# A change to a kernel

A Trainium2 kernel in raw Bass. Each change is traced through the code before it is run; then its result is given, and at the end why.

## The inputs

From the reference program:

~~~python
kernel_name = 'mk_seq_postln_d1_jaxref_r8_f4a712'
_drawn_inputs = setup_inputs
def setup_inputs(seed: int=0):
    np.random.seed(seed)
    _w = jnp.asarray
    def _L0_attn_setup():
        import jax, jax.numpy as jnp
        import numpy as np
        B, T, DM = (2, 256, 128)
        DH = 128
        NH = DM // DH
        ROTARY_BASE = 10000.0
        def fractional_rope(x, base):
            dh = x.shape[-1]
            rot, skip = jnp.split(x, 2, axis=-1)
            width = rot.shape[-1]
            half = width // 2
            t = rot.shape[-2]
            positions = jnp.arange(t)[:, None]
            dims = jnp.arange(half)
            ang_freqs = jnp.power(base, -dims / half)[None, :]
            radians = positions * ang_freqs
            cos = jnp.cos(radians).astype(x.dtype)
            sin = jnp.sin(radians).astype(x.dtype)
            even, odd = jnp.split(rot, 2, axis=-1)
            r_even = even * cos - odd * sin
            r_odd = even * sin + odd * cos
            return jnp.concatenate([r_even, r_odd, skip], axis=-1)
        key = jax.random.key(seed)
        ks = jax.random.split(key, 5)
        scale = (1.0 / DM) ** 0.5
        x = jax.random.normal(ks[0], (B, T, DM), dtype=jnp.float32)
        wq = jax.random.normal(ks[1], (NH, DM, DH), dtype=jnp.float32) * scale
        wk = jax.random.normal(ks[2], (NH, DM, DH), dtype=jnp.float32) * scale
        wv = jax.random.normal(ks[3], (NH, DM, DH), dtype=jnp.float32) * scale
        wo = jax.random.normal(ks[4], (NH * DH, DM), dtype=jnp.float32) * (1.0 / (NH * DH)) ** 0.5
        return {'x': x, 'wq': wq, 'wk': wk, 'wv': wv, 'wo': wo}
    _L0_attn_in = _L0_attn_setup()
    def _L0_ffn_setup():
        import jax, jax.numpy as jnp
        import numpy as np
        def _binarize(w):
            alpha = jax.lax.stop_gradient(jnp.mean(jnp.abs(w), axis=1, keepdims=True))
            bw = alpha * jnp.sign(w)
            return w + jax.lax.stop_gradient(bw - w)
        key = jax.random.key(seed)
        k1, k2, k3, k4, k5 = jax.random.split(key, 5)
        D, H = (128, 512)
        x = jax.random.normal(k1, (64, 196, D), dtype=jnp.float32)
        w1 = jax.random.normal(k2, (H, D), dtype=jnp.float32) * 0.02
        b1 = jax.random.normal(k3, (H,), dtype=jnp.float32) * 0.02
        w2 = jax.random.normal(k4, (D, H), dtype=jnp.float32) * 0.02
        b2 = jax.random.normal(k5, (D,), dtype=jnp.float32) * 0.02
        return {'x': x, 'w1': w1, 'b1': b1, 'w2': w2, 'b2': b2}
    _L0_ffn_in = _L0_ffn_setup()
    _d = {'L0_attn_x': _L0_attn_in['x'], 'L0_attn_wq': _L0_attn_in['wq'], 'L0_attn_wk': _L0_attn_in['wk'], 'L0_attn_wv': _L0_attn_in['wv'], 'L0_attn_wo': _L0_attn_in['wo'], 'L0_ffn_w1': _L0_ffn_in['w1'], 'L0_ffn_b1': _L0_ffn_in['b1'], 'L0_ffn_w2': _L0_ffn_in['w2'], 'L0_ffn_b2': _L0_ffn_in['b2']}
    _x0 = _d['L0_attn_x']
    _d['L0_attn_x'] = jax.random.normal(jax.random.fold_in(jax.random.key(seed), 1), (8, 1024, 128), dtype=_x0.dtype)
    del _x0
    return _d
def setup_inputs(seed=0):
    import zlib
    import numpy as np
    out = dict(_drawn_inputs(seed))
    spreads = {}
    factors = {'L0_attn_wq': 6.157, 'L0_attn_wk': 6.087, 'L0_ffn_b1': 8.0, 'L0_ffn_b2': 2.786}
    for name, (base, spread) in spreads.items():
        noise = np.random.default_rng([zlib.crc32(name.encode()), seed]).standard_normal(out[name].shape)
        drawn = base * np.exp(spread * noise) if base else spread * noise
        out[name] = jnp.asarray(drawn.astype(out[name].dtype))
    for name, factor in factors.items():
        out[name] = (out[name] * factor).astype(out[name].dtype)
    return out
~~~

## The kernel

This version passes the check below. Parts that the changes do not touch are left out, as marked.

~~~python
import numpy as np
import concourse.bass as bass
from concourse import mybir
from contextlib import ExitStack
F32 = mybir.dt.float32
F32R = mybir.dt.float32r
BF16 = mybir.dt.bfloat16
ALU = mybir.AluOpType
ACT = mybir.ActivationFunctionType
AX = mybir.AxisListType
LN_EPS = 1e-5
MASKED = -1e30
def attention_ffn_kernel(nc, x, wq, wk, wv, wo, w1, b1, w2, b2, cos_t, sin_t, out):
    B, T, D = x.shape
    H = w1.shape[0]
    P = 128
    NT = T // P
    NF = H // P
    BANK = 512
    TG = BANK // P
    NG = NT // TG
    ROT = D // 2
    BLK = 32
    NB = P // BLK
    QK = 2 * D
    GROUPS = (range(0, 4), range(4, NT))
    SPOT = {r: (g, rows[-1] - r) for g, rows in enumerate(GROUPS) for r in rows}
    SQUARES = [TG * rows[-1] + 1 for rows in GROUPS]
    GROUP_IN = 16 * NB * NB
    LN_STEPS = 8
    LN2_STEPS = 9
    LAST = B - 1
    LATE = GROUPS[1]
    SHARED = (LAST - 2, LAST - 1)
    BY_PE = {rc: n + 1 for n, rc in enumerate((r, c) for c in (0, LAST) for r in LATE)}
    ctx = ExitStack()
    with ctx:
        def sb(name, shape, dt=F32):
            return ctx.enter_context(nc.sbuf_tensor(name, shape, dt))
        def sem(name):
            return ctx.enter_context(nc.semaphore(name))
        ident = sb("ident", [P, P])
# ... lines 43 to 45 left out
        sin_sb = sb("sin_sb", [P, NT, ROT])
# ... lines 47 to 57 left out
        xT = sb("xT", [P, T])
        xT_hi = sb("xT_hi", [P, T], F32R)
        xT_lo = sb("xT_lo", [P, T], F32R)
# ... lines 61 to 65 left out
        xa = [sb(f"xa{i}", [P, NT, D]) for i in range(2)]
# ... lines 67 to 93 left out
        pairs = [ctx.enter_context(nc.psum_tensor(f"pair{i}", [P, 2 * BANK], F32)) for i in range(3)]
        banks = [ctx.enter_context(nc.psum_tensor(f"bank{i}", [P, BANK], F32)) for i in range(2)]
        pair_of, bank_of = {}, {}
        s_wvo_in, s_wq_in, s_wk_in, s_table_in, s_ffn_in = (
            sem(n) for n in ("s_wvo_in", "s_wq_in", "s_wk_in", "s_table_in", "s_ffn_in"))
        s_bias_in = sem("s_bias_in")
        s_xq_in = sem("s_xq_in")
        s_x0_in = [sem(f"s_x0_in{h}") for h in range(NG)]
        s_xa_in, s_stored = ([sem(f"{n}{i}") for i in range(2)] for n in ("s_xa_in", "s_stored"))
# ... lines 103 to 107 left out
        def sems(name, n):
            return [sem(f"{name}{i}") for i in range(n)]
        s_qk, s_qkT, s_score, s_px, s_attn = (
            sems("s_qk", NG), sems("s_qkT", 4), sems("s_score", NT), sems("s_px", NT), sems("s_attn", NG))
        s_x1T, s_up, s_down, s_yTok = sems("s_x1T", NG), sems("s_up", NF), sems("s_down", NG), sems("s_yTok", NG)
        s_xT_hi, s_tok, s_qkT_hi, s_exp, s_pxT = (
            sems("s_xT_hi", NG), sems("s_tok", NG), sems("s_qkT_hi", 4), sems("s_exp", NT), sems("s_pxT", NG))
        s_x1T_hi, s_gelu, s_hid_hi, s_yT = sems("s_x1T_hi", NG), sems("s_gelu", NF), sems("s_hid_hi", NF), sems("s_yT", NG)
        s_xT, s_rot_mul, s_qkT_lo, s_max, s_turned = (
            sems("s_xT", NG), sems("s_rot_mul", NG), sems("s_qkT_lo", 4), sems("s_max", NT), sems("s_turned", NT))
        s_rinv, s_res1, s_stat1, s_x1, s_x1T_lo = (
            sems("s_rinv", NG), sems("s_res1", NT), sems("s_stat1", NG), sems("s_x1", NG), sems("s_x1T_lo", NG))
# ... lines 120 to 124 left out
        s_xT_lo, s_rot_add, s_hid_lo, s_ln1, s_ln2 = (
            sems("s_xT_lo", NG), sems("s_rot_add", NG), sems("s_hid_lo", NF), sems("s_ln1", NG), sem("s_ln2"))
        def half(h):
            return slice(h * BANK, (h + 1) * BANK)
        def tiles(h):
            return range(TG * h, TG * (h + 1))
        def by_squares(r, c):
            return sum((r, i) not in BY_PE for i in range(c + 1))
        def carried(g, c):
            return (16 * NB if g == 0 else GROUP_IN) * by_squares(GROUPS[g][-1], c)
        def squares(r, first, last):
            return slice(SPOT[r][1] + TG * first, SPOT[r][1] + TG * last + 1, TG)
        def columns(r):
            first = BANK - (r + 1) * P // 2 if r == TG else 0
            return first, first + (r + 1) * P
        def live(c):
            return 0 <= c < B
        def tokens_of(c):
            return x[c].rearrange("(n p) d -> p n d", p=P)
        low_dram = nc.dram_tensor("low_squares", (P, NB, SQUARES[0], BLK), F32, kind="Internal").ap()
        block = ctx.enter_context(nc.Block())
        @block.sync
        def _(sp):
            def stripe(c, n):
                return (xq[n * BLK:(n + 1) * BLK, :].rearrange("j (m i) -> j m i", i=BLK),
                        x[c].rearrange("(m j) d -> j m d", j=BLK)[:, :, n * BLK:(n + 1) * BLK])
            sp.dma_start(xa[0][:, 0:TG, :], tokens_of(0)[:, 0:TG, :]).then_inc(s_x0_in[0], 16)
            sp.dma_start(w_raw[:, D:2 * D], wk[0]).then_inc(s_wk_in, 16)
            for n in range(NB):
                sp.dma_start(*stripe(1, n)).then_inc(s_xq_in, 16)
            sp.dma_start(wv_sb, wv[0]).then_inc(s_wvo_in, 16)
            sp.dma_start(wo_sb, wo).then_inc(s_wvo_in, 16)
            sp.dma_start(w1_sb, w1.rearrange("(p f) d -> p f d", f=NF)).then_inc(s_ffn_in, 16)
            sp.dma_start(w2_sb, w2).then_inc(s_ffn_in, 16)
            sp.dma_start(b1_sb[:, :], b1.rearrange("(p f) -> p f", f=NF)).then_inc(s_bias_in, 16)
            sp.dma_start(b2_sb[:, :], b2.rearrange("(p a) -> p a", a=1)).then_inc(s_bias_in, 16)
            def stripes(c):
                for h in range(NG):
                    sp.wait_ge(s_xT[h], c)
                for n in range(NB):
                    sp.dma_start(*stripe(c, n)).then_inc(s_xq_in, 16)
            def tokens(c):
                if c > 1:
                    sp.wait_ge(s_res1[NT - 1], c - 1)
                sp.dma_start(xa[c % 2][:, :, :], tokens_of(c)).then_inc(s_xa_in[c % 2], 16)
            def carry(g, c):
                if by_squares(GROUPS[g][-1], c) == 1:
                    sp.wait_ge(s_const, 5 + 4)
                sp.wait_ge(s_turned[GROUPS[g][-1]], by_squares(GROUPS[g][-1], c))
                if c > 0:
                    sp.wait_ge(s_px[GROUPS[g][-1]], c)
                for n in range(NB):
                    for k in range(NB):
                        sp.dma_start(probT[g][k * BLK:(k + 1) * BLK, n, :, :],
                                     turned[g][n * BLK:(n + 1) * BLK, k, :, :]).then_inc(s_probT_in[g], 16)
            def low_out(c):
                if c == 0:
                    sp.wait_ge(s_const, 5 + 4)
                else:
                    sp.wait_ge(s_probT_in[0], carried(0, c - 1))
                sp.wait_ge(s_turned[GROUPS[0][-1]], c + 1)
                sp.dma_start(low_dram, turned[0][:, :, :, :]).then_inc(s_low_out, 16)
            def low_in(c):
                sp.wait_ge(s_low_out, 16 * (c + 1))
                if c > 0:
                    sp.wait_ge(s_px[GROUPS[0][-1]], c)
                blocks = low_dram.rearrange("(n j) k m i -> k j n (m i)", j=BLK)
                for k in range(NB):
                    sp.dma_start(probT[0][k * BLK:(k + 1) * BLK, :, :, :].rearrange("j n m i -> j n (m i)"), blocks[k]
                                 ).then_inc(s_probT_in[0], 16)
            def store(c):
                sp.wait_ge(s_y, c + 1)
                if c in SHARED:
                    sp.wait_ge(s_y_pool, 1 + SHARED.index(c))
                sp.dma_start(out[c].rearrange("(n p) d -> p n d", p=P), res2[c % 2][:, :, :]).then_inc(s_stored[c % 2], 16)
            def store_half(h, c):
                sp.wait_ge(s_y_act, h + 1)
                sp.wait_ge(s_y_dve, h + 1)
                ts = slice(TG * h, TG * (h + 1))
                sp.dma_start(out[c].rearrange("(n p) d -> p n d", p=P)[:, ts, :], res2[c % 2][:, ts, :]
                             ).then_inc(s_stored[c % 2], 16)
            stripes(2)
            low_out(0)
            low_in(0)
            stripes(3)
            tokens(1)
            stripes(B - 4)
            low_out(1)
            low_in(1)
            carry(1, 1)
            tokens(2)
            stripes(B - 3)
            low_out(2)
            low_in(2)
            carry(1, 2)
            stripes(B - 2)
            tokens(3)
            low_out(3)
            low_in(3)
# ... lines 224 to 252 left out
        def _(pool):
            pool.memset(ident[:, :], 0.0).then_inc(s_const, 1)
            pool.wait_ge(s_const, 1)
            pool.affine_select(out=ident[:, :], in_=ident[:, :], compare_op=ALU.not_equal, fill=1.0,
# ... lines 257 to 267 left out
                def after(n):
                    pool.wait_ge(done, before + n)
# ... lines 270 to 277 left out
                pool.tensor_scalar(part, m2, 1.0 / D, LN_EPS, ALU.mult, ALU.add).then_inc(done, 1)
                after(4)
                pool.tensor_tensor(square, semi, semi, ALU.mult).then_inc(done, 1)
                after(6)
                pool.tensor_tensor(part, part, square, ALU.add).then_inc(done, 1)
                after(7)
                pool.tensor_tensor(rstd, part, minus_half[:, ts], ALU.pow).then_inc(done, 1)
            def xT_low(h, c):
                pool.wait_ge(s_xT_hi[h], c + 1)
                if c > 0:
                    pool.wait_ge(s_qk[h], c)
                pool.tensor_tensor(xT_lo[:, half(h)], xT[:, half(h)], xT_hi[:, half(h)].bitcast(F32),
                                   ALU.subtract).then_inc(s_xT_lo[h], 1)
            def rotation_sum(h, c):
                pool.wait_ge(s_rot_mul[h], c + 1)
                if c > 0:
                    pool.wait_ge(s_qkT[2 * h + 1], c)
                four = tok[:, TG * h:TG * (h + 1), :].rearrange("p n (j d) -> p n j d", d=D)
                pool.tensor_tensor(four[:, :, :, 0:ROT], rot_cos[:, h, :, :, :], rot_sin[:, h, :, :, :],
                                   ALU.add).then_inc(s_rot_add[h], 1)
            def first_factors(h, c):
                pool.wait_ge(s_stat1[h], c + 1)
                norm_factors(stat1, ln1, slice(TG * h, TG * (h + 1)), s_ln1[h], LN_STEPS * c, 1.0)
            def second_factors(c):
                pool.wait_ge(s_stat2[0], c + 1)
                pool.wait_ge(s_stat2[1], c + 1)
                if c > 0:
                    pool.wait_ge(s_y, c)
                norm_factors(stat2, ln2, slice(0, NT), s_ln2, LN2_STEPS * c, -1.0)
                pool.wait_ge(s_ln2, LN2_STEPS * c + LN_STEPS)
                pool.tensor_tensor(ln2[:, 6, :], ln2[:, 2, :], ln2[:, 7, :], ALU.mult).then_inc(s_ln2, 1)
            def first_rstd(h, c):
                ts = slice(TG * h, TG * (h + 1))
                pool.wait_ge(s_ln1[h], LN_STEPS * c + 3)
                pool.tensor_tensor(ln1[:, 7, ts], ln1[:, 5, ts], minus_half[:, ts], ALU.pow).then_inc(s_ln1[h], 1)
            def second_rstd(h, c):
                ts = slice(TG * h, TG * (h + 1))
                pool.wait_ge(s_ln2_end[h], 3)
                pool.tensor_tensor(ln2[:, 7, ts], ln2[:, 5, ts], minus_half[:, ts], ALU.pow).then_inc(s_ln2_end[h], 1)
                pool.wait_ge(s_ln2_end[h], 4)
                pool.tensor_tensor(ln2[:, 6, ts], ln2[:, 4, ts], ln2[:, 7, ts], ALU.mult).then_inc(s_ln2_end[h], 1)
            def second_norm(t, c):
                if t == TG:
                    pool.wait_ge(s_ln2, LN2_STEPS * (c + 1))
                ins = pool.tensor_scalar(res2[c % 2][:, t, :], res2[c % 2][:, t, :], ln2[:, 7, t:t + 1], ln2[:, 6, t:t + 1],
                                         ALU.mult, ALU.add)
                if t == NT - 1:
                    ins.then_inc(s_y_pool, 1)
            def hidden_low(j, c):
                pool.wait_ge(s_hid_hi[j], c + 1)
                if c > 0:
                    pool.wait_ge(s_down[NG - 1], c)
                pool.tensor_tensor(hid_lo[:, j, :], hid[:, j, :], hid_hi[:, j, :].bitcast(F32),
                                   ALU.subtract).then_inc(s_hid_lo[j], 1)
            xT_low(0, 1)
            xT_low(1, 1)
            rotation_sum(0, 1)
            rotation_sum(1, 1)
            xT_low(0, 2)
            xT_low(1, 2)
            rotation_sum(0, 2)
            xT_low(0, 3)
            xT_low(1, 3)
            first_factors(0, 0)
            rotation_sum(1, 2)
# ... lines 343 to 421 left out
        def _(pe):
            def keep_warm(n):
                for _ in range(n):
                    pe.matmul(pairs[2][:, 0:BANK], warm[:, 0:P], warm[:, :], start=True, stop=True)
            pe.wait_ge(s_warm, 1)
            keep_warm(8)
            pe.wait_ge(s_const, 2)
            def wait_freed(task, i, c):
                if task == "score":
                    pe.wait_ge(s_exp[i], c + 1)
                if task == "x0T":
                    pe.wait_ge(s_xT_lo[i], 1)
                if task == "wvo":
                    pe.wait_ge(s_prep, 2)
                if task == "qk":
                    pe.wait_ge(s_tok[i], c + 1)
                if task == "up":
                    pe.wait_ge(s_gelu[i], c + 1)
                if task == "up_half":
                    h, q = divmod(i, 2)
                    for j in (2 * q, 2 * q + 1):
                        pe.wait_ge(s_hid_lo[j], c + 1 + h)
                if task == "rowT":
                    pe.wait_ge(s_rowT_act, BY_PE[i, c])
                    pe.wait_ge(s_rowT_dve, BY_PE[i, c])
                if task == "px":
                    pe.wait_ge(s_pxT[i], c + 1)
                if task == "attn":
                    pe.wait_ge(s_res1[TG * i + TG - 1], c + 1)
                if task == "down":
                    pe.wait_ge(s_yT[i], c + 1)
# ... lines 453 to 458 left out
                if task == "yTok":
                    pe.wait_ge(s_res2[i], c + 1)
            def next_pair(*task):
                pair_of[task] = pairs[len(pair_of) % len(pairs)]
                if len(pair_of) > len(pairs):
                    wait_freed(*list(pair_of)[-1 - len(pairs)])
                return pair_of[task]
            def next_bank(*task):
                bank_of[task] = banks[len(bank_of) % len(banks)]
                if len(bank_of) > len(banks):
                    wait_freed(*list(bank_of)[-1 - len(banks)])
                return bank_of[task]
            def turn_x0(h):
                pe.wait_ge(s_x0_in[h], 16)
                dst = next_bank("x0T", h, 0)
                for t in range(TG):
                    ins = pe.transpose(dst[:, t * P:(t + 1) * P], xa[0][:, TG * h + t, :], ident[:, :])
                ins.then_inc(s_xT[h], 1)
            def setup_turn_wv():
                pe.wait_ge(s_wvo_in, 32)
                pe.transpose(next_bank("wvo", 0, 0)[:, 0:P], wv_sb, ident[:, :]).then_inc(s_prep_pe, 1)
            def setup_wvo():
                pe.wait_ge(s_prep, 1)
                pe.matmul(bank_of["wvo", 0, 0][:, P:P + D], wvT, wo_sb, start=True, stop=True).then_inc(s_prep_pe, 1)
            def fill(n):
                if len(pair_of) >= len(pairs):
                    wait_freed(*list(pair_of)[-len(pairs)])
                for _ in range(n):
                    pe.matmul(pairs[len(pair_of) % len(pairs)][:, 0:BANK], warm[:, 0:P], warm[:, :], start=True, stop=True)
            def setup_turn_sgn1():
                pe.wait_ge(s_signs, 1)
                dst = next_bank("sgn", 0, 0)
                for f in range(NF):
                    ins = pe.transpose(dst[:, f * P:(f + 1) * P], sgn1[:, f, :], ident[:, :])
                ins.then_inc(s_signs_pe, 1)
            def setup_turn_sgn2():
                pe.wait_ge(s_signs, 2)
                dst = next_bank("sgn", 1, 0)
                blocks = sgn2.rearrange("d (p f) -> d f p", f=NF)
                for f in range(NF):
                    ins = pe.transpose(dst[:, f * P:(f + 1) * P], blocks[:, f, :], ident[:, :])
                ins.then_inc(s_signs_pe, 1)
            def scores(r, c):
                for n in (0, 1) if r < TG else (2, 3):
                    pe.wait_ge(s_qkT_lo[n], c + 1)
                dst = next_pair("score", r, c)
                me = slice(r * P, (r + 1) * P)
                parts = [(qkT_hi, qkT_hi), (qkT_hi, qkT_lo), (qkT_lo, qkT_hi)]
                first, last = columns(r)
                for lo, hi in ((first, min(last, BANK)), (BANK, last)):
                    if lo >= hi:
                        continue
                    for n, (qp, kp) in enumerate(parts):
                        ins = pe.matmul(dst[:, lo:hi], qp[:, 0, me], kp[:, 1, lo - first:hi - first],
                                        start=n == 0, stop=n == 2)
                ins.then_inc(s_score[r], 1)
            def weigh_group(g, first, last, c):
                rows = GROUPS[g]
                if first == 0:
# ... lines 518 to 520 left out
                    elif g == 0:
                        pe.wait_ge(s_xa_in[c % 2], 16 * ((c + 1) // 2))
                    pe.wait_ge(s_probT_in[g], carried(g, c))
                    next_bank("px", g, c)
# ... lines 525 to 542 left out
            def project_out(h, c):
                if c == 0 and h == 0:
                    pe.wait_ge(s_prep, 2)
                pe.wait_ge(s_pxT[h], c + 1)
                dst = next_bank("attn", h, c)
                for t in range(TG):
                    ins = pe.matmul(dst[:, t * D:(t + 1) * D], pxT[:, TG * (h + 1) - 1 - t, :], wvo[:, :], start=True, stop=True)
                ins.then_inc(s_attn[h], 1)
            def turn_x1(h, c):
                pe.wait_ge(s_x1[h], c + 1)
                dst = next_bank("x1T", h, c)
                for t in range(TG):
                    ins = pe.transpose(dst[:, t * P:(t + 1) * P], x1[c % 2][:, TG * h + t, :], ident[:, :])
                ins.then_inc(s_x1T[h], 1)
            def up(j, c):
# ... lines 558 to 566 left out
                ins.then_inc(s_up[j], 1)
            def project(h, c):
                pe.wait_ge(s_xT_lo[h], c + 1)
                if c == 0 and h == 0:
                    pe.wait_ge(s_wqk, 2)
                dst = next_pair("qk", h, c)
                for n in range(TG):
                    me = slice((TG * h + n) * P, (TG * h + n + 1) * P)
                    cols = slice(n * QK, (n + 1) * QK)
                    pe.matmul(dst[:, cols], xT_hi[:, me], w_hi[:, :], start=True, stop=False)
                    pe.matmul(dst[:, cols], xT_hi[:, me], w_lo[:, :], start=False, stop=False)
                    ins = pe.matmul(dst[:, cols], xT_lo[:, me], w_hi[:, :], start=False, stop=True)
                ins.then_inc(s_qk[h], 1)
            def turn_qk(n, c):
                pe.wait_ge(s_rot_add[n // 2], c + 1)
                pe.wait_ge(s_tok[n // 2], c + 1)
                dst = next_bank("qkT", n, c)
                for t in range(TG):
                    ins = pe.transpose(dst[:, t * P:(t + 1) * P],
                                       tok[:, TG * (n // 2) + t, (n % 2) * D:(n % 2 + 1) * D], ident[:, :])
                ins.then_inc(s_qkT[n], 1)
            def down(h, c):
                dst = next_bank("down", h, c)
                for j in range(NF):
                    pe.wait_ge(s_hid_lo[j], c + 1)
                    pe.matmul(dst[:, :], sgn2T[:, j, :], hid_hi[:, j, half(h)], start=j == 0, stop=False)
                    ins = pe.matmul(dst[:, :], sgn2T[:, j, :], hid_lo[:, j, half(h)], start=False, stop=j == NF - 1)
                ins.then_inc(s_down[h], 1)
            def turn_row(r, c):
                pe.wait_ge(s_exp[r], c + 1)
                dst = next_pair("rowT", r, c)
                for j in range(r + 1):
                    ins = pe.transpose(dst[:, j * P:(j + 1) * P], prob[r % 3][:, j * P:(j + 1) * P], ident[:, :])
                ins.then_inc(s_rowT, 1)
            def up_half(h, q, c):
                pe.wait_ge(s_x1T_lo[h], c + 1)
                dst = next_pair("up_half", 2 * h + q, c)
                for k in range(2):
                    j = 2 * q + k
                    pe.matmul(dst[:, half(k)], sgn1T[:, j, :], x1T_hi[:, half(h)], start=True, stop=False)
                    ins = pe.matmul(dst[:, half(k)], sgn1T[:, j, :], x1T_lo[:, half(h)], start=False, stop=True)
                ins.then_inc(s_up[2 * h + q], 1)
            def down_quarter(j, h, c):
                if j == 0:
                    next_bank("down", h, c)
                dst = bank_of["down", h, c]
                pe.wait_ge(s_hid_lo[j], c + 1 + h)
                pe.matmul(dst[:, :], sgn2T[:, j, :], hid_hi[:, j, half(h)], start=j == 0, stop=False)
                ins = pe.matmul(dst[:, :], sgn2T[:, j, :], hid_lo[:, j, half(h)], start=False, stop=j == NF - 1)
                if j == NF - 1:
                    ins.then_inc(s_down[h], 1)
            def turn_y(h, c):
                pe.wait_ge(s_yT[h], c + 1)
                dst = next_bank("yTok", h, c)
                for t in range(TG):
                    me = slice((TG * h + t) * P, (TG * h + t + 1) * P)
                    ins = pe.transpose(dst[:, t * P:(t + 1) * P], yT[:, me], ident[:, :])
                ins.then_inc(s_yTok[h], 1)
            turn_x0(0)
            turn_x0(1)
            keep_warm(4)
            project(0, 0)
            project(1, 0)
            keep_warm(3)
            turn_qk(0, 0)
            turn_qk(1, 0)
            keep_warm(6)
            setup_turn_wv()
            scores(0, 0)
            scores(1, 0)
            fill(2)
            turn_qk(2, 0)
            scores(2, 0)
            scores(3, 0)
            setup_wvo()
            project(0, 1)
            turn_qk(3, 0)
            project(1, 1)
            setup_turn_sgn1()
            setup_turn_sgn2()
            scores(4, 0)
            scores(5, 0)
            scores(6, 0)
            scores(7, 0)
            turn_qk(0, 1)
# ... lines 652 to 882 left out
            turn_y(0, B - 1)
            down_quarter(2, 1, B - 1)
            down_quarter(3, 1, B - 1)
            turn_y(1, B - 1)
        @block.scalar
        def _(act):
            act.dma_start(w_raw[:, 0:D], wq[0]).then_inc(s_wq_in, 16)
            act.dma_start(xa[0][:, TG:NT, :], tokens_of(0)[:, TG:NT, :]).then_inc(s_x0_in[1], 16)
            act.dma_start(cos_sb[:, :, :], cos_t).then_inc(s_table_in, 16)
            act.dma_start(sin_sb[:, :, :], sin_t).then_inc(s_table_in, 16)
            def exponentials(r, c):
                act.wait_ge(s_max[r], c + 1)
                if c > 0 and r % TG == 0:
                    act.wait_ge(s_rinv[r // TG], c)
                if r >= 3 or c > 0:
                    last = (r - 3, c) if r >= 3 else ((6, 7, 5)[r], c - 1)
                    if last in BY_PE:
                        act.wait_ge(s_rowT, BY_PE[last])
                    else:
                        act.wait_ge(s_turned[last[0]], by_squares(*last))
                act.activation(prob[r % 3][:, 0:(r + 1) * P], pair_of["score", r, c][:, slice(*columns(r))], ACT.Exp,
                               scale=-1.0, bias=negmax[:, r:r + 1], accum_out=rowsum[:, r:r + 1]).then_inc(s_exp[r], 1)
            def setup_signs():
                act.wait_ge(s_ffn_in, 16 * 2)
                act.activation(sgn1, w1_sb, ACT.Sign).then_inc(s_signs, 1)
                act.activation(sgn2, w2_sb, ACT.Sign).then_inc(s_signs, 1)
            def setup_magnitudes():
                act.wait_ge(s_ffn_in, 16 * 2)
                for f in range(NF):
                    act.activation(magnitude[:, 0, f * D:(f + 1) * D], w1_sb[:, f, :], ACT.Abs, scale=1.0 / D,
                                   accum_out=alpha1[:, f:f + 1])
                act.activation(magnitude[:, 1, :], w2_sb, ACT.Abs, scale=1.0 / H, accum_out=alpha2[:, 0:1]).then_inc(s_sums, 1)
            def setup_weights():
                act.wait_ge(s_bias_in, 16 * 2)
                act.wait_ge(s_signs_pe, 1)
                act.activation(sgn1T[:, :, :].rearrange("p f m -> p (f m)"), bank_of["sgn", 0, 0][:, :], ACT.Copy)
                act.wait_ge(s_signs_pe, 2)
                act.wait_ge(s_sums, 2)
                act.activation(sgn2T[:, :, :].rearrange("p f m -> p (f m)"), bank_of["sgn", 1, 0][:, :], ACT.Copy
                               ).then_inc(s_weights, 1)
            def xT_high(h, c):
                act.wait_ge(s_xT[h], c + 1)
                if c > 0:
                    act.wait_ge(s_qk[h], c)
                src = bank_of["x0T", h, 0][:, :] if c == 0 else xT[:, half(h)]
                act.activation(xT_hi[:, half(h)], src, ACT.Copy).then_inc(s_xT_hi[h], 1)
            def tok_copy(h, c):
                act.wait_ge(s_rot_mul[h], c + 1)
                if c > 0:
                    act.wait_ge(s_qkT[2 * h + 1], c)
                act.activation(tok[:, TG * h:TG * (h + 1), :].rearrange("p n (j d) -> p n j d", d=D)[:, :, :, ROT:D],
                               pair_of["qk", h, c][:, :].rearrange("p (n j d) -> p n j d", j=2, d=D)[:, :, :, ROT:D],
                               ACT.Copy).then_inc(s_tok[h], 1)
            def pxT_copy(h, c):
                act.wait_ge(s_px[TG * h + TG - 1], c + 1)
                if c > 0:
                    act.wait_ge(s_attn[h], c)
                act.activation(pxT[:, TG * h:TG * (h + 1), :].rearrange("p n c -> p (n c)"), bank_of["px", h, c][:, :],
                               ACT.Copy).then_inc(s_pxT[h], 1)
            def qkT_high(n, c):
                act.wait_ge(s_qkT[n], c + 1)
                if c > 0 and n == 0:
                    act.wait_ge(s_score[NT - 1], c)
                act.activation(qkT_hi[:, n % 2, half(n // 2)], bank_of["qkT", n, c][:, :], ACT.Copy).then_inc(s_qkT_hi[n], 1)
            def x1T_high(h, c):
                act.wait_ge(s_x1T[h], c + 1)
                if c > 0:
                    act.wait_ge(s_up[NF - 1], c)
                act.activation(x1T_hi[:, half(h)], bank_of["x1T", h, c][:, :], ACT.Copy).then_inc(s_x1T_hi[h], 1)
            def gelu(j, c):
                act.wait_ge(s_up[j], c + 1)
                if c > 0:
                    act.wait_ge(s_hid_lo[j], c)
                act.activation(hid[:, j, :], pair_of["up", j, c][:, :], ACT.Gelu, bias=b1_sb[:, j:j + 1],
                               scale=alpha1[:, j:j + 1]).then_inc(s_gelu[j], 1)
            def hidden_high(j, c):
                act.wait_ge(s_gelu[j], c + 1)
                if c > 0:
                    act.wait_ge(s_down[NG - 1], c)
                act.activation(hid_hi[:, j, :], hid[:, j, :], ACT.Copy).then_inc(s_hid_hi[j], 1)
            def gelu_half(h, j, c):
                act.wait_ge(s_up[2 * h + j // 2], c + 1)
                mine = pair_of["up_half", 2 * h + j // 2, c][:, half(j % 2)]
                act.activation(mine, mine, ACT.Gelu, bias=b1_sb[:, j:j + 1], scale=alpha1[:, j:j + 1]
                               ).then_inc(s_gelu[j], 1)
            def hidden_high_half(h, j, c):
                act.wait_ge(s_gelu[j], c + 1 + h)
                act.wait_ge(s_down[NG - 1], c)
                act.activation(hid_hi[:, j, half(h)], pair_of["up_half", 2 * h + j // 2, c][:, half(j % 2)],
                               ACT.Copy).then_inc(s_hid_hi[j], 1)
            def y_half(h, c):
                act.wait_ge(s_down[h], c + 1)
                if c > 0:
                    act.wait_ge(s_yTok[h], c)
                act.activation(yT[:, half(h)], bank_of["down", h, c][:, :], ACT.Identity, bias=b2_sb[:, 0:1],
                               scale=alpha2[:, 0:1]).then_inc(s_yT[h], 1)
# ... lines 979 to 989 left out
            def row_copy(r, c):
                g = SPOT[r][0]
                act.wait_ge(s_rowT, BY_PE[r, c])
                if c > 0:
                    act.wait_ge(s_px[NT - 1], c)
                act.activation(probT[g][:, :, squares(r, 0, TG - 1), :].rearrange("p n m j -> p m n j"),
                               pair_of["rowT", r, c][:, 0:BANK].rearrange("p (m n j) -> p m n j", n=NB, j=BLK),
                               ACT.Copy).then_inc(s_rowT_act, 1)
            xT_high(0, 0)
            xT_high(1, 0)
            tok_copy(0, 0)
            qkT_high(0, 0)
            qkT_high(1, 0)
            tok_copy(1, 0)
            xT_high(0, 1)
            setup_signs()
            exponentials(0, 0)
            exponentials(1, 0)
            xT_high(1, 1)
            exponentials(2, 0)
            exponentials(3, 0)
            qkT_high(2, 0)
            qkT_high(3, 0)
            setup_magnitudes()
            tok_copy(0, 1)
            tok_copy(1, 1)
            exponentials(4, 0)
            setup_weights()
# ... lines 1018 to 1307 left out
        def _(dve):
            def setup_wvT():
                dve.wait_ge(s_prep_pe, 1)
                dve.tensor_copy(wvT, bank_of["wvo", 0, 0][:, 0:P]).then_inc(s_prep, 1)
            def setup_wqk():
                q_part = w_raw[:, 0:D]
                dve.wait_ge(s_wq_in, 16)
                dve.tensor_scalar(q_part, q_part, 1.0 / D, None, ALU.mult).then_inc(s_sums, 1)
                dve.wait_ge(s_wk_in, 16)
                dve.wait_ge(s_sums, 1)
                dve.tensor_copy(w_hi[:, :], w_raw).then_inc(s_wqk, 1)
                dve.wait_ge(s_wqk, 1)
                dve.tensor_tensor(w_lo[:, :], w_raw, w_hi[:, :].bitcast(F32),
                                  ALU.subtract).then_inc(s_wqk, 1)
            def setup_wvo():
                dve.wait_ge(s_prep_pe, 2)
                dve.tensor_copy(wvo[:, :], bank_of["wvo", 0, 0][:, P:P + D]).then_inc(s_prep, 1)
            def row_max(r, c):
                dve.wait_ge(s_score[r], c + 1)
                if r == 0 and c == 0:
                    dve.wait_ge(s_const, 5)
                mine = pair_of["score", r, c][:, slice(*columns(r))]
                dve.tensor_tensor_reduce(mine, mine, mask_row[:, T - (r + 1) * P:T], -1.0, -MASKED, ALU.add, ALU.min,
                                         negmax[:, r:r + 1]).then_inc(s_max[r], 1)
            def turn_row(r, c):
                dve.wait_ge(s_exp[r], c + 1)
                if r == GROUPS[0][0] and c > 0:
                    dve.wait_ge(s_low_out, 16 * c)
                if r == GROUPS[1][0] and by_squares(r, c) > 1:
                    dve.wait_ge(s_probT_in[1], carried(1, c - 1))
                g = SPOT[r][0]
                dve.transpose(turned[g][:, :, squares(r, 0, r), :].rearrange("p k m j -> p m k j"),
                              prob[r % 3][:, 0:(r + 1) * P].rearrange("p (m k j) -> p m k j", k=NB, j=BLK)
                              ).then_inc(s_turned[r], 1)
            def reciprocals(h, c):
                rows = slice(TG * h, TG * (h + 1))
                dve.wait_ge(s_exp[TG * h + TG - 1], c + 1)
                if c > 0:
                    dve.wait_ge(s_res1[TG * h + TG - 1], c)
                dve.reciprocal(rinv[:, rows], rowsum[:, rows]).then_inc(s_rinv[h], 1)
            def residual1(r, c):
                if r % TG == 0:
                    dve.wait_ge(s_rinv[r // TG], c + 1)
                    dve.wait_ge(s_attn[r // TG], c + 1)
                    if c > 0:
                        dve.wait_ge(s_x1[r // TG], c)
                me = slice((r % TG) * D, (r % TG + 1) * D)
                dve.scalar_tensor_tensor(res1[:, r, :], bank_of["attn", r // TG, c][:, me], rinv[:, r:r + 1],
                                         xa[c % 2][:, r, :], ALU.mult, ALU.add).then_inc(s_res1[r], 1)
            def statistics1(r, c):
                dve.wait_ge(s_res1[r], c + 1)
                ins = dve.bn_stats(stat1[:, r, :], res1[:, r, :])
                if r % TG == TG - 1:
                    ins.then_inc(s_stat1[r // TG], 1)
            def first_norm(t, c):
                if t % TG == 0:
                    dve.wait_ge(s_ln1[t // TG], LN_STEPS * c + (4 if c == LAST else LN_STEPS))
                    if c > 1:
                        dve.wait_ge(s_res2[t // TG], c - 1)
                ins = dve.tensor_scalar(x1[c % 2][:, t, :], res1[:, t, :], ln1[:, 2, t:t + 1], ln1[:, 7, t:t + 1],
                                        ALU.subtract, ALU.mult)
                if t % TG == TG - 1:
                    ins.then_inc(s_x1[t // TG], 1)
            def row_copy(r, c):
                g = SPOT[r][0]
                dve.wait_ge(s_rowT, BY_PE[r, c])
                if c > 0:
                    dve.wait_ge(s_px[NT - 1], c)
                dve.tensor_copy(probT[g][:, :, squares(r, TG, r), :].rearrange("p n m j -> p m n j"),
                                pair_of["rowT", r, c][:, BANK:(r + 1) * P].rearrange("p (m n j) -> p m n j", n=NB, j=BLK)
                                ).then_inc(s_rowT_dve, 1)
            def hidden_high_half(h, j, c):
                dve.wait_ge(s_gelu[j], c + 1 + h)
                dve.wait_ge(s_down[NG - 1], c)
                dve.tensor_copy(hid_hi[:, j, half(h)], pair_of["up_half", 2 * h + j // 2, c][:, half(j % 2)]
                                ).then_inc(s_hid_hi[j], 1)
            def hidden_low_half(h, j, c):
                dve.wait_ge(s_hid_hi[j], c + 1 + h)
                dve.tensor_tensor(hid_lo[:, j, half(h)], pair_of["up_half", 2 * h + j // 2, c][:, half(j % 2)],
                                  hid_hi[:, j, half(h)].bitcast(F32), ALU.subtract).then_inc(s_hid_lo[j], 1)
            def means(stat, ln, h, done, before):
                ts = slice(TG * h, TG * (h + 1))
                for t in tiles(h):
                    ins = dve.bn_aggr(ln[:, 2:4, t], stat[:, t, :])
                ins.then_inc(done, 1)
                dve.wait_ge(done, before + 1)
                dve.tensor_scalar(ln[:, 4, ts], ln[:, 2, ts], -1.0, None, ALU.mult).then_inc(done, 1)
                dve.tensor_scalar(ln[:, 5, ts], ln[:, 3, ts], LN_EPS, None, ALU.add).then_inc(done, 1)
            def first_means(h, c):
                dve.wait_ge(s_stat1[h], c + 1)
                if h == 0:
                    dve.wait_ge(s_x1[NG - 1], c)
                dve.wait_ge(s_ln1[h], LN_STEPS * c)
                means(stat1, ln1, h, s_ln1[h], LN_STEPS * c)
            def second_means(h, c):
                dve.wait_ge(s_stat2[h], c + 1)
                if h == 0:
                    dve.wait_ge(s_y, c)
                    dve.wait_ge(s_y_pool, len(SHARED))
                    dve.wait_ge(s_ln2, LN2_STEPS * c)
                means(stat2, ln2, h, s_ln2_end[h], 0)
            def second_norm(t, c):
                if t % TG == 2:
                    dve.wait_ge(s_ln2_end[t // TG], 5)
                ins = dve.tensor_scalar(res2[c % 2][:, t, :], res2[c % 2][:, t, :], ln2[:, 7, t:t + 1], ln2[:, 6, t:t + 1],
                                        ALU.mult, ALU.add)
                if t % TG == 3:
                    ins.then_inc(s_y_dve, 1)
            def x1T_low(h, c):
                dve.wait_ge(s_x1T_hi[h], c + 1)
                dve.tensor_tensor(x1T_lo[:, half(h)], bank_of["x1T", h, c][:, :], x1T_hi[:, half(h)].bitcast(F32),
                                  ALU.subtract).then_inc(s_x1T_lo[h], 1)
            def residual2(h, c):
                dve.wait_ge(s_yTok[h], c + 1)
                if h == 0 and c > 1:
                    dve.wait_ge(s_stored[c % 2], 16 * (c // 2))
                dve.tensor_tensor(res2[c % 2][:, TG * h:TG * (h + 1), :],
                                  bank_of["yTok", h, c][:, :].rearrange("p (n d) -> p n d", d=D),
                                  x1[c % 2][:, TG * h:TG * (h + 1), :], ALU.add).then_inc(s_res2[h], 1)
            def statistics2(h, c):
                dve.wait_ge(s_res2[h], c + 1)
                if h == 0 and c > 0:
                    dve.wait_ge(s_ln2, LN2_STEPS * c)
                for t in tiles(h):
                    ins = dve.bn_stats(stat2[:, t, :], res2[c % 2][:, t, :])
                ins.then_inc(s_stat2[h], 1)
            def x_squares(h, c):
                if h == 0:
                    dve.wait_ge(s_xq_in, 16 * NB * c)
                if c > 1:
                    dve.wait_ge(s_xT_lo[h], c)
                dve.transpose(xT[:, half(h)], xq[:, half(h)]).then_inc(s_xT[h], 1)
            def first_rotation_sum(h):
                dve.wait_ge(s_rot_mul[h], 1)
                four = tok[:, TG * h:TG * (h + 1), :].rearrange("p n (j d) -> p n j d", d=D)
                dve.tensor_tensor(four[:, :, :, 0:ROT], rot_cos[:, h, :, :, :], rot_sin[:, h, :, :, :],
                                  ALU.add).then_inc(s_rot_add[h], 1)
            def x0T_low(h):
                dve.wait_ge(s_xT_hi[h], 1)
                dve.tensor_tensor(xT_lo[:, half(h)], bank_of["x0T", h, 0][:, :], xT_hi[:, half(h)].bitcast(F32),
                                  ALU.subtract).then_inc(s_xT_lo[h], 1)
            def rotate(h, c):
                if c == 0 and h == 0:
                    dve.wait_ge(s_table_in, 32)
                dve.wait_ge(s_qk[h], c + 1)
                if c > 0:
                    dve.wait_ge(s_rot_add[h], c)
                rows = slice(TG * h, TG * (h + 1))
                def both(table):
                    return table.unsqueeze(2).broadcast_to([P, TG, 2, table.shape[-1]])
                turning = pair_of["qk", h, c][:, :].rearrange("p (n j d) -> p n j d", j=2, d=D)[:, :, :, 0:ROT]
                dve.tensor_tensor(rot_cos[:, h, :, :, :], turning, both(cos_sb[:, rows, :]), ALU.mult)
                dve.tensor_tensor(rot_sin[:, h, :, :, 0:BLK], turning[:, :, :, BLK:ROT], both(sin_sb[:, rows, 0:BLK]),
                                  ALU.mult)
                dve.tensor_tensor(rot_sin[:, h, :, :, BLK:ROT], turning[:, :, :, 0:BLK], both(sin_sb[:, rows, BLK:ROT]),
                                  ALU.mult).then_inc(s_rot_mul[h], 1)
            def qkT_low(n, c):
                dve.wait_ge(s_qkT_hi[n], c + 1)
                dve.tensor_tensor(qkT_lo[:, n % 2, half(n // 2)], bank_of["qkT", n, c][:, :],
                                  qkT_hi[:, n % 2, half(n // 2)].bitcast(F32), ALU.subtract).then_inc(s_qkT_lo[n], 1)
            dve.memset(warm[:, :], 0.0).then_inc(s_warm, 1)
            setup_wqk()
            x0T_low(0)
            x0T_low(1)
            rotate(0, 0)
            first_rotation_sum(0)
            rotate(1, 0)
            x_squares(0, 1)
            qkT_low(0, 0)
            qkT_low(1, 0)
            first_rotation_sum(1)
            setup_wvT()
            row_max(0, 0)
            row_max(1, 0)
            x_squares(1, 1)
            turn_row(0, 0)
            row_max(2, 0)
            row_max(3, 0)
            setup_wvo()
            turn_row(1, 0)
            turn_row(2, 0)
            turn_row(3, 0)
            qkT_low(2, 0)
            qkT_low(3, 0)
# ... lines 1492 to 1939 left out
def rotation_tables(T, D, base=10000.0):
    P = 128
    half = D // 4
    freqs = np.power(np.float32(base), -np.arange(half, dtype=np.float32) / np.float32(half), dtype=np.float32)
    radians = np.arange(T, dtype=np.float32)[:, None] * freqs[None, :]
    cos, sin = np.cos(radians), np.sin(radians)
    tables = []
    for halves in ((cos, cos), (-sin, sin)):
        rows = np.concatenate(halves, axis=1).reshape(T // P, P, 2 * half)
        tables.append(np.ascontiguousarray(rows.transpose(1, 0, 2)))
    return tables
_INS = ['L0_attn_x', 'L0_attn_wq', 'L0_attn_wk', 'L0_attn_wv', 'L0_attn_wo',
        'L0_ffn_w1', 'L0_ffn_b1', 'L0_ffn_w2', 'L0_ffn_b2']
def kernel(**inputs):
# ... lines 1954 to 1959 left out
    for name, a in given.items():
        arrays[f"in_{name}_dram"] = a
        args.append(nc.dram_tensor(f"in_{name}_dram", a.shape, mybir.dt.from_np(a.dtype), kind="ExternalInput").ap())
    shape = given['L0_attn_x'].shape
    args.append(nc.dram_tensor("out_0_dram", shape, F32, kind="ExternalOutput").ap())
# ... lines 1965 to 1968 left out
~~~

## The check

Each version is built for the chip and then run in the instruction-level simulator with its race detector on. The run must end, and the outputs must be finite and agree with the reference within bounds. A version can fail by a data race, a semaphore race, a deadlock, NaN or inf, wrong values, a read of memory that it has not written, or a refusal by the build. The simulator fills memory that was never written with NaN and refuses most reads of bytes that still belong to an earlier tile. The race detector takes semaphore waits and drains, with what follows from them, as order. Queue order serves between TensorE's matmuls and transposes, except in the row-tile case below; on another engine it does not order a compute instruction's write after an earlier compute instruction's read, whatever the distance. It also counts as data races, when nothing orders them, two engines on one PSUM bank and 32-partition quadrant, reads included; two matmuls from different row tiles of one tiling mode into one bank and quadrant; and two Pool instructions in which different Q7 cores both read or both write the same 16 partitions, the cores being counted from each operand's start partition. A wait on an engine's compute instruction covers its earlier compute instructions. Most reads of SBUF or PSUM bytes last written under another tensor's name are refused, padding included.

## Change 1, to the kernel above

~~~diff
--- before.py
+++ after.py
@@ -150,8 +150,8 @@
                         x[c].rearrange("(m j) d -> j m d", j=BLK)[:, :, n * BLK:(n + 1) * BLK])
             sp.dma_start(xa[0][:, 0:TG, :], tokens_of(0)[:, 0:TG, :]).then_inc(s_x0_in[0], 16)
             sp.dma_start(w_raw[:, D:2 * D], wk[0]).then_inc(s_wk_in, 16)
-            for n in range(NB):
-                sp.dma_start(*stripe(1, n)).then_inc(s_xq_in, 16)
+            sp.dma_start(sin_sb[:, :, :], sin_t).then_inc(s_table_in, 16)
+            sp.dma_start(xa[1][:, :, :], tokens_of(1)).then_inc(s_xa_in[1], 16)
             sp.dma_start(wv_sb, wv[0]).then_inc(s_wvo_in, 16)
             sp.dma_start(wo_sb, wo).then_inc(s_wvo_in, 16)
             sp.dma_start(w1_sb, w1.rearrange("(p f) d -> p f d", f=NF)).then_inc(s_ffn_in, 16)
@@ -159,13 +159,13 @@
             sp.dma_start(b1_sb[:, :], b1.rearrange("(p f) -> p f", f=NF)).then_inc(s_bias_in, 16)
             sp.dma_start(b2_sb[:, :], b2.rearrange("(p a) -> p a", a=1)).then_inc(s_bias_in, 16)
             def stripes(c):
-                for h in range(NG):
-                    sp.wait_ge(s_xT[h], c)
+                if c > 2:
+                    for h in range(NG):
+                        sp.wait_ge(s_xT[h], c)
                 for n in range(NB):
                     sp.dma_start(*stripe(c, n)).then_inc(s_xq_in, 16)
             def tokens(c):
-                if c > 1:
-                    sp.wait_ge(s_res1[NT - 1], c - 1)
+                sp.wait_ge(s_res1[NT - 1], c - 1)
                 sp.dma_start(xa[c % 2][:, :, :], tokens_of(c)).then_inc(s_xa_in[c % 2], 16)
             def carry(g, c):
                 if by_squares(GROUPS[g][-1], c) == 1:
@@ -207,7 +207,6 @@
             low_out(0)
             low_in(0)
             stripes(3)
-            tokens(1)
             stripes(B - 4)
             low_out(1)
             low_in(1)
@@ -284,8 +283,7 @@
                 pool.tensor_tensor(rstd, part, minus_half[:, ts], ALU.pow).then_inc(done, 1)
             def xT_low(h, c):
                 pool.wait_ge(s_xT_hi[h], c + 1)
-                if c > 0:
-                    pool.wait_ge(s_qk[h], c)
+                pool.wait_ge(s_qk[h], c)
                 pool.tensor_tensor(xT_lo[:, half(h)], xT[:, half(h)], xT_hi[:, half(h)].bitcast(F32),
                                    ALU.subtract).then_inc(s_xT_lo[h], 1)
             def rotation_sum(h, c):
@@ -329,8 +327,6 @@
                     pool.wait_ge(s_down[NG - 1], c)
                 pool.tensor_tensor(hid_lo[:, j, :], hid[:, j, :], hid_hi[:, j, :].bitcast(F32),
                                    ALU.subtract).then_inc(s_hid_lo[j], 1)
-            xT_low(0, 1)
-            xT_low(1, 1)
             rotation_sum(0, 1)
             rotation_sum(1, 1)
             xT_low(0, 2)
@@ -431,6 +427,9 @@
                     pe.wait_ge(s_exp[i], c + 1)
                 if task == "x0T":
                     pe.wait_ge(s_xT_lo[i], 1)
+                if task == "xbT":
+                    for h in range(NG):
+                        pe.wait_ge(s_xT_lo[h], c + 1)
                 if task == "wvo":
                     pe.wait_ge(s_prep, 2)
                 if task == "qk":
@@ -473,6 +472,14 @@
                 dst = next_bank("x0T", h, 0)
                 for t in range(TG):
                     ins = pe.transpose(dst[:, t * P:(t + 1) * P], xa[0][:, TG * h + t, :], ident[:, :])
+                ins.then_inc(s_xT[h], 1)
+            def turn_x_early(h):
+                if h == 0:
+                    pe.wait_ge(s_xa_in[1], 16)
+                    next_pair("xbT", 0, 1)
+                dst = pair_of["xbT", 0, 1]
+                for t in tiles(h):
+                    ins = pe.transpose(dst[:, t * P:(t + 1) * P], xa[1][:, t, :], ident[:, :])
                 ins.then_inc(s_xT[h], 1)
             def setup_turn_wv():
                 pe.wait_ge(s_wvo_in, 32)
@@ -627,19 +634,18 @@
             keep_warm(4)
             project(0, 0)
             project(1, 0)
-            keep_warm(3)
+            turn_x_early(0)
             turn_qk(0, 0)
             turn_qk(1, 0)
-            keep_warm(6)
+            turn_x_early(1)
             setup_turn_wv()
             scores(0, 0)
             scores(1, 0)
-            fill(2)
+            project(0, 1)
             turn_qk(2, 0)
             scores(2, 0)
             scores(3, 0)
             setup_wvo()
-            project(0, 1)
             turn_qk(3, 0)
             project(1, 1)
             setup_turn_sgn1()
@@ -889,7 +895,6 @@
             act.dma_start(w_raw[:, 0:D], wq[0]).then_inc(s_wq_in, 16)
             act.dma_start(xa[0][:, TG:NT, :], tokens_of(0)[:, TG:NT, :]).then_inc(s_x0_in[1], 16)
             act.dma_start(cos_sb[:, :, :], cos_t).then_inc(s_table_in, 16)
-            act.dma_start(sin_sb[:, :, :], sin_t).then_inc(s_table_in, 16)
             def exponentials(r, c):
                 act.wait_ge(s_max[r], c + 1)
                 if c > 0 and r % TG == 0:
@@ -924,7 +929,12 @@
                 act.wait_ge(s_xT[h], c + 1)
                 if c > 0:
                     act.wait_ge(s_qk[h], c)
-                src = bank_of["x0T", h, 0][:, :] if c == 0 else xT[:, half(h)]
+                if c == 0:
+                    src = bank_of["x0T", h, 0][:, :]
+                elif c == 1:
+                    src = pair_of["xbT", 0, 1][:, half(h)]
+                else:
+                    src = xT[:, half(h)]
                 act.activation(xT_hi[:, half(h)], src, ACT.Copy).then_inc(s_xT_hi[h], 1)
             def tok_copy(h, c):
                 act.wait_ge(s_rot_mul[h], c + 1)
@@ -998,14 +1008,14 @@
             xT_high(0, 0)
             xT_high(1, 0)
             tok_copy(0, 0)
+            xT_high(0, 1)
             qkT_high(0, 0)
             qkT_high(1, 0)
             tok_copy(1, 0)
-            xT_high(0, 1)
+            xT_high(1, 1)
             setup_signs()
             exponentials(0, 0)
             exponentials(1, 0)
-            xT_high(1, 1)
             exponentials(2, 0)
             exponentials(3, 0)
             qkT_high(2, 0)
@@ -1433,8 +1443,8 @@
                 ins.then_inc(s_stat2[h], 1)
             def x_squares(h, c):
                 if h == 0:
-                    dve.wait_ge(s_xq_in, 16 * NB * c)
-                if c > 1:
+                    dve.wait_ge(s_xq_in, 16 * NB * (c - 1))
+                if c > 2:
                     dve.wait_ge(s_xT_lo[h], c)
                 dve.transpose(xT[:, half(h)], xq[:, half(h)]).then_inc(s_xT[h], 1)
             def first_rotation_sum(h):
@@ -1442,9 +1452,12 @@
                 four = tok[:, TG * h:TG * (h + 1), :].rearrange("p n (j d) -> p n j d", d=D)
                 dve.tensor_tensor(four[:, :, :, 0:ROT], rot_cos[:, h, :, :, :], rot_sin[:, h, :, :, :],
                                   ALU.add).then_inc(s_rot_add[h], 1)
-            def x0T_low(h):
-                dve.wait_ge(s_xT_hi[h], 1)
-                dve.tensor_tensor(xT_lo[:, half(h)], bank_of["x0T", h, 0][:, :], xT_hi[:, half(h)].bitcast(F32),
+            def xT_low_early(h, c):
+                dve.wait_ge(s_xT_hi[h], c + 1)
+                if c > 0:
+                    dve.wait_ge(s_qk[h], c)
+                src = bank_of["x0T", h, 0][:, :] if c == 0 else pair_of["xbT", 0, 1][:, half(h)]
+                dve.tensor_tensor(xT_lo[:, half(h)], src, xT_hi[:, half(h)].bitcast(F32),
                                   ALU.subtract).then_inc(s_xT_lo[h], 1)
             def rotate(h, c):
                 if c == 0 and h == 0:
@@ -1467,19 +1480,19 @@
                                   qkT_hi[:, n % 2, half(n // 2)].bitcast(F32), ALU.subtract).then_inc(s_qkT_lo[n], 1)
             dve.memset(warm[:, :], 0.0).then_inc(s_warm, 1)
             setup_wqk()
-            x0T_low(0)
-            x0T_low(1)
+            xT_low_early(0, 0)
+            xT_low_early(1, 0)
             rotate(0, 0)
             first_rotation_sum(0)
             rotate(1, 0)
-            x_squares(0, 1)
+            xT_low_early(0, 1)
             qkT_low(0, 0)
             qkT_low(1, 0)
+            xT_low_early(1, 1)
+            row_max(0, 0)
             first_rotation_sum(1)
             setup_wvT()
-            row_max(0, 0)
             row_max(1, 0)
-            x_squares(1, 1)
             turn_row(0, 0)
             row_max(2, 0)
             row_max(3, 0)
~~~

### Trace

1. Hunks in order.
 - SP prologue: the `stripe(1, n)` loads into `xq` go. A `sin_sb` load (`s_table_in`) and an `xa[1]` load (`s_xa_in[1]`) come in.
 - `stripes(c)` waits on `s_xT` only for c > 2. `tokens(c)` always waits on `s_res1[7]`, and the `tokens(1)` call goes.
 - Pool: `xT_low` waits `s_qk[h] >= c` unconditionally. The calls `xT_low(0..1, 1)` go.
 - PE: `wait_freed` gains "xbT". `turn_x_early(h)` writes a pair and increments `s_xT[h]`. `keep_warm(3)`, `keep_warm(6)` and `fill(2)` go, and `project(0, 1)` moves up.
 - ACT: the `sin_sb` load goes. `xT_high` at c = 1 reads the pair, and both c = 1 calls move.
 - DVE: `x_squares` counts from c - 1. `xT_low_early` replaces `x0T_low` and serves c = 0 and 1. `first_rotation_sum(1)`, `setup_wvT` and `row_max(0, 0)` change order.

2. Table loads. `rotate(0, 0)` waits `s_table_in` for 32. Cos on ACT gives 16 and sin on SP gives 16, both needed, so either completion order serves.

3. `xa[1]`. One DMA gives `s_xa_in[1]` 16 and `turn_x_early(0)` waits 16. `weigh_group` at c = 1 waits 16*((1+1)//2) = 16, as before. The next writer is `tokens(3)`, behind `s_res1[7] >= 2`. That increment needs `s_attn[1] >= 2`, a PE increment later than both early turns. `tokens(2)` waits for 1, as before. Could `xa[1]` share bytes with a weight staging view such as `w_raw`? The definitions of those views are left out. The printed `xa` line makes its own tensors, so nothing printed shows an overlap.

4. `xq` counts. `stripes(2)` is now the first writer, so it needs no wait; it gives 16*4 = 64. `x_squares(0, 2)` waits 16*4*(2-1) = 64. `stripes(3)` waits `s_xT[0]` and `s_xT[1]` for 3 (c = 0 and 1 from PE, c = 2 from DVE), so `xq` has been read. Middle trip: `x_squares(0, 4)` waits 192, from stripes 2, 3 and 4. Last: c = 7 waits 384 = 6*64. The counts agree.

5. `xT`. Its first write is now at c = 2, and no earlier reader is left: c = 1 on ACT and DVE reads PSUM. For c = 3 the wait is `s_xT_lo[h] >= 3`, which is Pool's c = 2 read; ACT's read precedes it through `s_xT_hi[h] >= 3`. The first Pool read, `xT_low(0, 2)`, follows `s_xT_hi[0] >= 3`, which follows `x_squares(0, 2)`.

6. Semaphores with two incrementing engines. `s_xT[h]` takes values 1 and 2 from PE and 3 from DVE. Can DVE increment early? `x_squares(h, 2)` lies behind `xT_low_early(h, 1)` on DVE, which waits `s_xT_hi[h] >= 2`, which waits `s_xT[h] >= 2`. `s_xT_lo[h]` takes 1 and 2 from DVE and 3 from Pool. Pool waits `s_qk[h] >= 2`, and `project(h, 1)` had waited `s_xT_lo[h] >= 2`. Both are ordered.

7. Pair ring. The insertions are qk(0,0) on pair 0, qk(1,0) on 1, xbT on 2, score0 on 0, score1 on 1, qk(0,1) on 2, score2 on 0, score3 on 1, qk(1,1) on 2, score4 on 0.
 - score0 waits `s_tok[0] >= 1`, and score1 waits `s_tok[1] >= 1`. Each tok copy follows `s_rot_mul`, so DVE's reads are over.
 - qk(0,1) takes the freed xbT: `s_xT_lo` of both halves >= 2. That covers the DVE reads, and the ACT reads through `s_xT_hi`.
 - `keep_warm(4)` writes pair 2 before xbT on the same PE queue, and PSUM writes from TensorE land in issue order according to the Trainium skill.

8. Banks inside xbT. `tiles(1)` gives columns 512 to 1023, the second bank; half 0 is the first. While PE turns half 1, ACT and DVE may read half 0 in another bank. Within a half, DVE waits for ACT's `s_xT_hi`. There is no collision, and both operands are legal: fp32 reads of PSUM and SBUF writes, one PSUM input on DVE.

9. Reuse of `xT_hi` and `xT_lo` at c = 1. ACT waits `s_qk[h] >= 1`, and `project(h, 0)` waited for DVE's c = 0 low part, which read `xT_hi`. DVE waits `s_qk[h] >= 1` before rewriting `xT_lo`. At c = 2 the same holds with `s_qk[h] >= 2`. Token order: `tokens_of(1)` transposed puts token n*128+p in column n*128+p, as for c = 0.

10. Is there a cycle at the start? PE runs projects, `turn_x_early(0)` (needs only the DMA), and turn_qk 0 and 1 (need DVE's rotate and sum and ACT's tok copy, all placed ahead). ACT's `xT_high(0, 1)` needs the early turn, which precedes turn_qk on PE. ACT's `tok_copy(1, 0)` needs `rotate(1, 0)`, ahead of `xT_low_early(0, 1)` on DVE. ACT's `xT_high(1, 1)` needs `turn_x_early(1)`, which is before `setup_turn_wv`. DVE's `xT_low_early(1, 1)` then runs before `row_max(0, 0)`, so `project(0, 1)` is released. `turn_qk(2, 0)` needs `first_rotation_sum(1)`, after `row_max(0, 0)`, whose score was issued earlier. `setup_wvo` needs `setup_wvT`, which follows directly. No cycle appears.

11. The new dependence of `project(1, 1)`. It now waits for qk(0,1) freed, `s_tok[0] >= 2`; it used to wait for score2's exponential. That needs `rotate(0, 1)` on DVE, whose call is left out, after `qkT_low(3, 0)`. It would hang if `row_max(4, 0)` came before that rotate, since scores(4, 0) follows `project(1, 1)`. ACT places `tok_copy(0, 1)` and `tok_copy(1, 1)` before `exponentials(4, 0)`, which suggests the rotates come first but does not prove it. On ACT, nothing before `tok_copy(0, 1)` needs `project(1, 1)`. From score5 on, the tasks three back are as before: score5 waits on score3 and score6 on qk(1,1). Score5's own change drops an earlier wait on qk(0,1), already met by `project(1, 1)`.

12. Lost waits. Pool's dropped `xT_low(h, 1)` leaves `rotation_sum(0, 1)` first; it has its own waits on `s_rot_mul[0] >= 2` and `s_qkT[1] >= 1`. `first_rotation_sum(1)` still waits `s_rot_mul[1]`, and `turn_qk(2, 0)` waits both `s_rot_add[1]` and `s_tok[1]`.

13. Weighing. No printed line yields a fault. The riskiest new access is `project(0, 1)` overwriting pair 2 after both halves are read, closed by `pe.wait_ge(s_xT_lo[h], c + 1)` for both h. What remains open is the unseen DVE order around `rotate(0, 1)` and the unseen staging views. The forecast is a pass, with a hang as the likeliest alternative.

Verdict before the run: it passes the check (chance of passing: 83 in 100).

### Result

The version passed the check.

## Why change 1 passed

A near version deadlocked:

~~~text
DeadlockException: Deadlock detected!
simulate(): machine quiescent with 19 timeline(s) still parked — deadlock:
  Core 0: DVE waits for PE, PE waits for PL, PL waits for DVE.
  Core 0: DVE is stuck at I-3603 (CustomDveAnt, kernel.py:1341): s_score1 (Sem132) is 0 and must be >= 1. PE I-935 (Matmult, kernel.py:519) would add 1, but comes 2 instructions after I-933, where PE is stuck; 7 more instructions would add to it.
  Core 
~~~

From that version to this one:

~~~diff
--- before.py
+++ after.py
@@ -640,8 +640,7 @@
             turn_x_early(1)
             setup_turn_wv()
-            project(0, 1)
             scores(0, 0)
             scores(1, 0)
-            fill(2)
+            project(0, 1)
             turn_qk(2, 0)
             scores(2, 0)
@@ -1010,12 +1009,12 @@
             xT_high(1, 0)
             tok_copy(0, 0)
+            xT_high(0, 1)
             qkT_high(0, 0)
             qkT_high(1, 0)
             tok_copy(1, 0)
-            xT_high(0, 1)
+            xT_high(1, 1)
             setup_signs()
             exponentials(0, 0)
             exponentials(1, 0)
-            xT_high(1, 1)
             exponentials(2, 0)
             exponentials(3, 0)
@@ -1490,9 +1489,9 @@
             qkT_low(0, 0)
             qkT_low(1, 0)
+            xT_low_early(1, 1)
+            row_max(0, 0)
             first_rotation_sum(1)
             setup_wvT()
-            row_max(0, 0)
             row_max(1, 0)
-            xT_low_early(1, 1)
             turn_row(0, 0)
             row_max(2, 0)
~~~

It holds because nothing that DVE and ACT run ahead of `xT_low_early(1, 1)` needs work that PE issues after it needs "xbT" freed. That task is freed only by `pe.wait_ge(s_xT_lo[h], c + 1)` for both halves. The line that decides this is `project(0, 1)` after `scores(1, 0)`. `xT_low_early(1, 1)` before `row_max(0, 0)` only frees the pair sooner, and that placement in turn needs `xT_high(1, 1)` before `exponentials(0, 0)` on ACT.

In the near version the pair ring was qk(0,0), qk(1,0), xbT, qk(0,1), score0, score1. So `scores(1, 0)` took xbT's pair and waited for `s_xT_lo[1]` at 2. DVE would add that in `xT_low_early(1, 1)`, placed after `row_max(1, 0)`, which waits for `s_score[1]`.

The message fits. DVE is stuck with `s_score1` at 0. I-935 comes 2 after I-933, and row 1 issues three matmuls, so PE is likely stuck at the first. The 7 more adders are c = 1 to 7. "PE waits for PL" likely names Pool's later increment of the same semaphore; the message is cut.

With `project(0, 1)` later, score1 reuses qk(1,0)'s pair, and its ring wait is only for `s_tok[1]` at 1. The rule comes from the code: in-order streams and the ring. The reorder of PE alone would likely break the cycle (not run).

On a chip. No chip run of this version is shown, and a pass in the simulator leaves that open.

The trace in hindsight. The forecast was right. Steps 7 and 10 decided it: the ring and the start order on PE, ACT and DVE. One false statement, in step 11: "From score5 on, the tasks three back are as before". Recounted, score5 formerly waited on qk(0,1) and now waits on score3, so the match starts at score6; the same step's next sentences contradict the false one, and no order breaks. Step 11 also rested on the left-out place of `rotate(0, 1)`, and step 3 on the left-out staging views. The result settles both doubts for the checker: no hang and no race was reported. Step 10 did not state that moving `xT_low_early(1, 1)` ahead of `row_max(0, 0)` requires `xT_high(1, 1)` ahead of `exponentials(0, 0)`, though it placed both.

To carry over. When a new task enters a rotating PSUM ring, recount which earlier task each later one waits on, and check that the freeing instruction does not stand, on its own engine, behind a wait for that later task.
